# A change to a kernel

A Trainium2 kernel in raw Bass. Each change is traced through the code before it is run; then its result is given, and at the end why.

## The inputs

From the reference program:

~~~python
kernel_name = 'mk_macaron_d1_jaxref_r4_9f0356'
~~~

The reference program's inputs, by name, type and shape:

~~~text
L0_attn_x: float32 [4, 512, 512]
L0_attn_W_qkvz: float32 [512, 12288]
L0_attn_W_ba: float32 [512, 64]
L0_attn_conv_w: float32 [8192, 4]
L0_attn_dt_bias: float32 [32]
L0_attn_A_log: float32 [32]
L0_attn_norm_w: float32 [128]
L0_attn_W_out: float32 [4096, 512]
L0_ffn_gate_cp: float32 [8134]
L0_ffn_up_cp: float32 [8134]
L0_ffn_down_cp: float32 [8134]
~~~

## The kernel

This version passes the check below. Parts that the changes do not touch are left out, as marked.

~~~python
from contextlib import ExitStack
import numpy as np
import concourse.bass as bass
from concourse import mybir
F32 = mybir.dt.float32
F16 = mybir.dt.float16
F32R = mybir.dt.float32r
BF16 = mybir.dt.bfloat16
U8 = mybir.dt.uint8
I32 = mybir.dt.int32
ALU = mybir.AluOpType
ACT = mybir.ActivationFunctionType
P = 128
B, S, H = 4, 512, 512
TOK = B * S
HB = H // P
NK, NV, R = 16, 32, 2
# ... lines 18 to 258 left out
def spline_phase(nc, geo, wts, sums_in, taps_in, phase_in, gpow_in, dpow_in, gmask_in, dmask_in, gsum_in, dsum_in, cst_in):
# ... lines 260 to 262 left out
    with ExitStack() as ctx:
# ... lines 264 to 298 left out
        with nc.Block() as block:
# ... lines 300 to 318 left out
            def _(dve):
# ... lines 320 to 325 left out
                def cubics(tap, phi, out, n, reach):
                    a1, a2, e, g, c1, c2, c3 = (t[:, 0:n] for t in work)
                    p0, p1, p2, p3 = (tap[:, k, :] for k in range(4))
# ... lines 329 to 1078 left out
K_U, Q_U, V0_U, V1_U, Z0_U, Z1_U = range(6)
UNIT_COL = [D, 0, 2 * D, 3 * D, 4 * D, 5 * D]
PART = HEADCOL // 3
STEPS = 2 * LEVELS
# ... lines 1083 to 1085 left out
def attn_phase(nc, w_qkvz, conv_w, norm_w, w_out, cst_in, cst16_in, resid, x_hi, x_lo, gate_dram, decay_dram, y_dram):
    with ExitStack() as ctx:
# ... lines 1088 to 1153 left out
        names = ["l_taps", "l_wo", "l_gates", "l_gb", "l_kq", "l_v", "l_z",
                 "s_proj", "s_z", "s_ss", "s_ktr", "s_dg", "s_g", "s_kq", "s_p", "s_t", "s_e", "s_t1", "s_v", "s_y", "s_u", "s_o", "s_gtr", "s_w",
                 "a_tap", "a_th", "a_thz", "a_ssk", "a_sq", "a_kn", "a_knT", "a_ex", "a_hi", "a_t", "a_t1", "a_v", "a_d", "a_sqo", "a_gt",
# ... lines 1157 to 1168 left out
        def wait(eng, name, value):
            value += AHEAD.get(name, 0)
            if value > 0:
                eng.wait_ge(sems[name], value)
# ... lines 1173 to 1233 left out
        def pe_pass(pe):
# ... lines 1235 to 1237 left out
            for j, has_delta, has_prep, behind, ends in slots():
                par = j % 2
                def bank_free(u, j):
                    if u == K_U:
                        wait(pe, "d_conv", 4 * j - 1)
                    if u == Q_U:
                        wait(pe, "d_conv", 4 * j)
                    if u == Z0_U:
                        wait(pe, "d_conv", 4 * j + 1 if has_prep else 4 * j - 1)
                    if u == Z1_U:
                        wait(pe, "d_conv", 4 * j + 2 if has_prep else 4 * j)
# ... lines 1249 to 1253 left out
                def proj_part(u, first, end, i=j):
                    if first == 0:
                        unit = i if u >= Z0_U else i + 1
                        if unit % B == 0:
                            if u >= Z0_U:
                                wait(pe, "p_z", unit // B + 1)
                            else:
                                wait(pe, "p_w", 2 * (unit // B) + (1 if u in (K_U, Q_U) else 2))
                        bank_free(u, i)
                    tok = (i if u >= Z0_U else i + 1) % B * S
# ... lines 1264 to 1267 left out
                    if end == 3 * HB:
                        own["s_z" if u >= Z0_U else "s_proj"].up(last)
                def proj(u, hbs, i=j):
                    proj_part(u, 3 * hbs[0], 3 * hbs[-1] + 3, i)
                def gate_part(u, first, end):
# ... lines 1273 to 1276 left out
                    for k in range(first, end):
                        c, hb = k // (3 * HB), k % (3 * HB) // 3
                        tok = j % B * S + (2 * (u - Z0_U) + c) * P
# ... lines 1280 to 1284 left out
                def turn_gated(h, of):
                    wait(pe, "p_gt", R * of + h + 1)
                    if h == 0:
                        wait(pe, "d_aqk", R * (j + 1))
                    else:
                        wait(pe, "d_lo", R * of + h)
                    for c in range(CH):
                        last = nc.tensor.transpose(ch(psM, c), gated_of(h)[:, c, :], ident)
                    own["s_gtr"].up(last)
                def out_product(c, of):
                    if of % B == 0 and c == 0:
                        wait(pe, "p_wo", R * (of // B + 1))
                    if c > 0:
                        wait(pe, "d_y", WPROD * of + c)
                    else:
                        wait(pe, "d_lo", R * (of + 1))
                    out = out_bank[:]
                    for h in range(R):
                        mm(out, ch(gt_hi[:, h], c), wo_hi[:, h, :], h == 0, False)
                        mm(out, ch(gt_hi[:, h], c), wo_lo[:, h, :], False, False)
                        last = mm(out, ch(gt_lo[:, h], c), wo_hi[:, h, :], False, h == R - 1)
                    own["s_w"].up(last)
                def sums():
                    wait(pe, "a_sq", j + 1)
                    wait(pe, "d_ss", j)
                    for c in range(CH):
                        last = mm(psS[:, c:c + 1], ch(sq[:, 1], c), ones[:, 0:1])
                    own["s_ss"].up(last)
                def turn_k():
                    wait(pe, "p_silu", 3 * j + 1)
                    wait(pe, "d_silu", j)
                    if has_delta:
                        wait(pe, "d_aqk", 2 * j + 2)
                    if behind:
                        wait(pe, "d_y", WPROD * j)
                    for c in range(CH):
                        last = nc.tensor.transpose(ch(psM, c), ch(cv_k, c), ident)
                    own["s_ktr"].up(last)
                def turn_kn():
                    wait(pe, "a_kn", j + 1)
                    for c in range(CH):
                        last = nc.tensor.transpose(ch(psM, c), kn[:, c, :], ident)
                    own["s_ktr"].up(last)
                def decay(i):
                    wait(pe, "p_gm", R * j + i + 1)
                    if i == 0:
                        wait(pe, "a_knT", j + 1)
                    else:
                        wait(pe, "a_ex", R * j + i)
                    hi, lo = (gm[:, k].rearrange("p c t -> p (c t)") for k in range(2))
                    mm(psM[:], sums_r[:], hi, True, False)
                    own["s_dg"].up(mm(psM[:], sums_r[:], lo, False, True))
                def gram_of(i):
                    wait(pe, "a_knT", i)
                    for c in range(CH):
                        last = mm(ch(psG, c), ch(knT, c), ch(knT, c))
                    own["s_g"].up(last)
                def kq_of(i):
                    wait(pe, "a_ex", R * i)
                    wait(pe, "p_silu", 3 * i - 1)
                    for c in range(CH):
                        last = mm(ch(psM, c), ch(knT, c), ch(cv_q, c))
                    own["s_kq"].up(last)
                def level_0(i, g):
                    wait(pe, "p_t0", R * i + g + 1)
                    if g == 0:
                        wait(pe, "d_nl", R * (i + 1))
                    else:
                        wait(pe, "a_sqo", R * i)
                        wait(pe, "d_gate", R * i)
                    mm(psT[g][:, S:2 * S], ident16, pm0[:, g])
                    for c in range(CH):
                        last = nc.tensor.matmul(ch(psT[g], c), ch(pm0[:, g], c), ident16, start=(c == 0), stop=True, skip_group_check=True)
                    own["s_t"].up(last)
                def parts(u, first, end, i=j):
                    return lambda: proj_part(u, first, end, i)
                fill = {s: [] for s in range(STEPS + 2)}
                gap = {g: [] for g in range(3 * CH)}
                def gates_in(u, first, end):
                    return lambda: gate_part(u, first, end)
                if has_delta:
                    fill[2].append(lambda: level_0(j, 1))
# ... lines 1367 to 1387 stand in the diff
                    fill[15] += [parts(V0_U, 4, 9), sums]
                    gap[0].append(parts(V0_U, 9, 12))
                    gap[1].append(lambda: gram_of(j + 1))
                    gap[2].append(lambda: decay(0))
                    gap[3].append(parts(V1_U, 0, 4))
                    gap[4] += [lambda: decay(1), parts(V1_U, 4, 5)]
                    gap[5].append(parts(V1_U, 5, 9))
                    gap[6].append(parts(V1_U, 9, 12))
                    gap[10] += [lambda: level_0(j + 1, 0), lambda: kq_of(j + 1)]
                    if j + 2 < UNITS:
                        gap[6].append(parts(K_U, 0, 1, j + 1))
                        gap[7].append(parts(K_U, 1, 5, j + 1))
                        gap[8].append(parts(K_U, 5, 7, j + 1))
                        gap[9].append(parts(K_U, 7, 12, j + 1))
                if not has_delta:
                    proj(K_U, range(HB))
                    proj_part(Q_U, 0, 9)
                for s in range(R, STEPS):
                    g, level = s % R, s // R
                    if has_delta:
                        if level == 1:
                            wait(pe, "a_hi", R * j + g + 1)
                            wait(pe, "a_sqo", R * j - 1 + g)
                            wait(pe, "d_gate", R * j)
                        wait(pe, "a_t", STEPS * j + s - R + 1)
                        for c in range(CH):
                            last = mm(ch(psP, c), ch(nlhi[:, g], c), ch(t16[:, g, 0], c))
                        own["s_p"].up(last)
                    for task in fill[s]:
                        task()
                    if has_delta:
                        wait(pe, "d_p", PSTEPS * j + s - R + 1)
                        for c in range(CH):
                            nc.tensor.matmul(half_of(ch(psT[g], c), level, 0), ch(t16[:, g, 1], c), half_of(ch(pm[:, g], c), level, 0),
                                             start=False, stop=True, skip_group_check=True)
                            last = nc.tensor.matmul(half_of(ch(psT[g], CH + c), level, 1), ch(pm[:, g], c),
                                                    half_of(ch(t16[:, g, 1], c), level, 1),
                                                    start=False, stop=True, skip_group_check=True)
                        own["s_t"].up(last)
                def residual(g):
                    wait(pe, "a_t", STEPS * (j + 1) - R + g + 1)
                    wait(pe, "p_lo", R * j + g + 1)
                    if g == 1:
                        wait(pe, "d_e", R * j + 1)
                    for c in range(CH):
                        mm(ch(psP, c), ch(nlhi[:, g], c), ch(t16[:, g, 0], c), True, False)
                        last = mm(ch(psP, c), ch(nllo[:, g], c), ch(t16[:, g, 0], c), False, True)
                    own["s_e"].up(last)
                def newton(g):
                    wait(pe, "d_e", R * j + g + 1)
                    for c in range(CH):
                        last = mm(ch(psT[g], c), ch(pm[:, g], c), ch(t16[:, g, 1], c))
                    own["s_t1"].up(last)
                if has_delta:
                    residual(0)
                for task in fill[STEPS]:
                    task()
                if has_delta:
                    residual(1)
                    newton(0)
                for task in fill[STEPS + 1]:
                    task()
                if has_delta:
                    newton(1)
                if has_prep:
                    turn_kn()
                    wait(pe, "d_ss", j + 1)
                if has_delta:
                    wait(pe, "d_silu", j)
                    wait(pe, "p_silu", 3 * j)
                    wait(pe, "a_t1", R * j + 1)
                def turn_v(c):
                    for h in range(R):
                        last = nc.tensor.matmul(psV[:, h, :], cv_v[:, par, h, c * P:(c + 1) * P], ident, start=h == 0, stop=True,
                                                is_transpose=True, skip_group_check=True)
                    return last
                for c in range(CH):
                    if has_delta:
                        if c == 0:
                            own["s_v"].up(turn_v(0))
# ... lines 1468 to 1502 left out
                if has_prep:
                    if j + 2 < UNITS:
                        proj_part(Q_U, 0, 9, j + 1)
                if ends:
                    for h in range(R):
                        turn_gated(h, j)
# ... lines 1509 to 1511 left out
        def act_pass(act):
            own = counters("a_")
            A = nc.scalar.activation
            for j, has_delta, has_prep, behind, ends in slots():
# ... lines 1516 to 1519 left out
                def tap(u, j=j):
                    wait(act, "s_proj", 4 * j + u + 1)
                    if u == Q_U and has_delta:
                        wait(act, "s_kq", j + 1)
                        wait(act, "p_qg", R * (j + 1))
                    if u == V0_U:
                        wait(act, "s_o", j)
                    own["a_tap"].up(A(conv_out(u), unit_bank[u][:], ACT.Copy, scale=cw[(j + 1) // B % 2][:, u, 3:4]))
                def tanh(u, i=j):
                    if u == K_U:
                        wait(act, "d_silu", i)
                    elif u == Q_U:
                        wait(act, "p_silu", 3 * i)
                    elif i >= 0:
                        wait(act, "d_z", 2 * i + u - 1)
                    else:
                        wait(act, "p_silu", 3 * i + u - 1)
                    wait(act, "d_conv", 4 * i + u + 1)
                    own["a_th"].up(A(th[:, u % 2, :], conv_out(u, i), ACT.Tanh, scale=0.5))
                def tanh_z(u):
                    if has_prep:
                        wait(act, "p_silu", 3 * j + u - 3)
                    elif u == Z0_U:
                        wait(act, "d_silu", j)
                    else:
                        wait(act, "p_silu", 3 * j)
                    wait(act, "s_z", 2 * j + u - 3)
                    own["a_thz"].up(A(th[:, u % 2, :], unit_bank[u][:], ACT.Tanh, scale=0.5))
                def square_q():
                    wait(act, "p_silu", 3 * j + 2)
                    wait(act, "s_ss", j)
                    own["a_sq"].up(A(sq[:, 1, :], conv_out(Q_U), ACT.Square))
                def square_k():
                    wait(act, "s_ktr", 2 * j + 1)
                    wait(act, "p_rk", 2 * j)
                    if has_delta:
                        wait(act, "p_ks", j + 1)
                    for c in range(CH):
                        last = A(kn[:, c, :], ch(psM, c), ACT.Square, scale=0.5 * D ** -0.5, accum_out=ss[:, c:c + 1])
                    own["a_ssk"].up(last)
                def scale_k():
                    wait(act, "p_rk", 2 * j + 1)
                    wait(act, "a_ssk", j + 1)
                    for c in range(CH):
                        last = A(kn[:, c, :], ch(psM, c), ACT.Copy, scale=scale[:, nxt, c:c + 1])
                    own["a_kn"].up(last)
                def copy_knT():
                    wait(act, "s_ktr", 2 * j + 2)
                    if has_delta:
                        wait(act, "p_kg", R * (j + 1))
                    own["a_knT"].up(A(knT[:], psM[:], ACT.Copy, scale=-1.0))
                def decay(i):
                    wait(act, "s_dg", R * j + i + 1)
                    if i == 0 and not has_delta:
                        wait(act, "p_z", 1)
                    elif i == 0 and kh + 1 < NK and j % B >= B - 2:
                        wait(act, "p_w", 2 * (kh + 1) + j % B - B + 3)
                    if has_delta:
                        wait(act, "d_aqk", R * (j + 1))
                    own["a_ex"].up(A(e2[:, i, :], psM[:], ACT.Exp))
                def high(i, g):
                    wait(act, "p_diag", R * i + g + 1)
                    own["a_hi"].up(A(nlhi[:, g, :], nl[:, g, :], ACT.Copy))
                def copy_t(i, s):
                    wait(act, "s_t", STEPS * i + s + 1)
                    if s < R:
                        own["a_t"].up(A(t16[:, s % R].rearrange("p a t -> p (a t)"), psT[s % R][:], ACT.Copy))
                    else:
                        own["a_t"].up(A(grown(t16[:, s % R].rearrange("p a t -> p (a t)"), s // R), grown(psT[s % R], s // R), ACT.Copy))
                def squares(h):
                    wait(act, "s_o", j + 1)
                    wait(act, "p_fr", j)
                    if h < R - 1:
                        wait(act, "d_gate", R * j + h + 1)
                    for c in range(CH):
                        last = A(osq[:, h, c * P:(c + 1) * P], ch(psO[h], c), ACT.Square, scale=2 * D ** -0.5, accum_out=sso[:, h, c:c + 1])
                    own["a_sqo"].up(last)
                def gated(of, h):
                    wait(act, "s_w", WPROD * of)
                    wait(act, "s_gtr", R * of + h + 1)
                    own["a_gt"].up(A(gt_hi[:, h, :], out_bank[:], ACT.Copy, scale=nw[:, 0:1]))
                steps = {s: [] for s in range(R, STEPS + 1)}
                if has_prep and not has_delta:
# ... lines 1603 to 1614 stand in the diff
                    steps[9].append(lambda: tanh_z(Z0_U))
                if has_prep:
                    steps[12].append(square_k)
                    steps[14].append(square_q)
                if has_delta:
                    steps[14].append(lambda: tanh_z(Z1_U))
                for s in range(R, STEPS + 1):
                    if has_delta and s < STEPS:
                        copy_t(j, s)
                    for task in steps[s]:
                        task()
                def inverse_out(g):
                    wait(act, "s_t1", R * j + g + 1)
                    own["a_t1"].up(A(t1[:, g, :], psT[g][:, 0:512], ACT.Copy))
                if has_delta:
                    inverse_out(0)
                if has_prep:
                    scale_k()
                if has_delta:
                    inverse_out(1)
                for c in range(CH):
                    if has_delta:
                        wait(act, "s_v", CH * j + c + 1)
                        own["a_v"].up(A(vp, psV, ACT.Copy))
                    if has_prep:
                        if c == 0:
                            copy_knT()
                        if c == 1:
                            decay(0)
                        if c == 3 and j + 2 < UNITS:
                            tap(K_U, j + 1)
                    if has_delta:
                        wait(act, "s_y", CH * j + c + 1)
                        for h in range(R):
                            own["a_d"].up(A(delta[:, h, :], ch(psY, h), ACT.Copy, scale=gcur[:, 2, at + c, h:h + 1]))
                    if has_prep:
                        if c == 0:
                            tap(V0_U)
                        if c == 1:
                            decay(1)
                            tanh(V0_U)
                        if c == 2:
                            tap(V1_U)
                            for g in range(R):
                                high(j + 1, g)
                if has_prep:
                    copy_t(j + 1, 0)
                if has_delta:
                    for h in reversed(range(R)):
                        squares(h)
                if has_prep:
                    copy_t(j + 1, 1)
                if ends:
                    for h in range(R):
                        gated(j, h)
            finish(act, own)
        def dve_pass(dve):
            own = counters("d_")
            V = nc.vector
            link = own["d_link"]
            def chain(ins):
                link.up(ins)
                dve.wait_ge(link.sem, link.n)
            for j, has_delta, has_prep, behind, ends in slots():
                nxt = (j + 1) % 2
                def conv_out(u):
                    return (cv_k[:], cv_q[:], cv_v[:, nxt, 0, :], cv_v[:, nxt, 1, :])[u]
                def conv(u, taps, j=j):
                    if 1 in taps:
                        wait(dve, "a_tap", 4 * j + u + 1)
                    out = conv_out(u)
                    for s in taps:
                        ins = V.scalar_tensor_tensor(out[:, s:S], unit_bank[u][:, 0:S - s], cw[(j + 1) // B % 2][:, u, 3 - s:4 - s],
                                                     out[:, s:S], ALU.mult, ALU.add)
                        if s == 3:
                            own["d_conv"].up(ins)
                        else:
                            chain(ins)
                def silu(u):
                    wait(dve, "a_th", 4 * j + u + 1)
                    own["d_silu"].up(V.scalar_tensor_tensor(conv_out(u), th[:, u % 2, :], 1.0, conv_out(u), ALU.add, ALU.mult))
                def silu_z(u):
                    wait(dve, "a_thz", 2 * j + u - 3)
                    wait(dve, "s_gtr", R * j)
                    own["d_z"].up(V.scalar_tensor_tensor(cv_z[:, u - Z0_U, :], th[:, u % 2, :], 1.0, unit_bank[u][:], ALU.add, ALU.mult))
                def sums():
                    wait(dve, "s_ss", j + 1)
                    wait(dve, "p_rk", 2 * j)
# ... lines 1703 to 1708 stand in the diff
                    if i % B == 0:
                        wait(dve, "l_gates", 16 * (i // B + 1))
                    own_gates, at = gates_of(i)
                    wait(dve, "p_ex", R * (i - 1) + h + 1)
                    wait(dve, "p_lo", R * i)
                    for c in range(CH):
                        last = V.scalar_tensor_tensor(ch(nl[:, h], c), ch(e2[:, h], c), own_gates[:, 1, at + c, h:h + 1], ch(psG, c),
                                                      ALU.mult, ALU.mult)
                    own["d_nl"].up(last)
                def low(h, of):
                    wait(dve, "a_gt", R * of + h + 1)
                    wait(dve, "s_dg", R * j if has_prep else R * (j - 1))
                    own["d_lo"].up(V.scalar_tensor_tensor(gt_lo[:, h, :], out_bank[:], nw[:, 0:1], gt_hi[:, h, :], ALU.mult, ALU.subtract))
                def out_add(c, of):
                    wait(dve, "s_w", WPROD * of + c + 1)
                    row = resid[:, of % B * CH + c, :]
                    own["d_y"].up(V.tensor_tensor(row, out_bank[:], row, ALU.add))
                steps = {s: [] for s in range(STEPS)}
                if has_prep and has_delta:
# ... lines 1728 to 1744 stand in the diff
                    if has_delta:
                        g, level = s % R, s // R
                        wait(dve, "s_p", PSTEPS * j + s - R + 1)
                        mask = cst16[:, C16_LEVEL + (level - 1) * P:C16_LEVEL + level * P]
                        own["d_p"].up(V.tensor_tensor(pm[:, g].rearrange("p (c t) -> p c t", c=CH), psP[:].rearrange("p (c t) -> p c t", c=CH),
                                                      mask.unsqueeze(1).to_broadcast([P, CH, P]), ALU.mult))
                    for task in steps[s]:
                        task()
                if has_delta:
                    for g in range(R):
                        wait(dve, "s_e", R * j + g + 1)
                        own["d_e"].up(V.tensor_tensor(pm[:, g].rearrange("p (c t) -> p c t", c=CH), psP[:].rearrange("p (c t) -> p c t", c=CH),
                                                      two16.unsqueeze(1).to_broadcast([P, CH, P]), ALU.add))
                if has_prep:
                    sums()
                if has_delta:
                    silu_z(Z1_U)
                for c in range(CH):
                    if has_delta and c < CH - 1:
                        wait(dve, "s_u", (CH - 1) * j + c + 1)
                        wait(dve, "p_dcy", j + 1)
                        for h in range(R):
                            if c == 0:
                                ins = V.tensor_copy(state[:, h, :], ch(psU, h))
                            else:
                                ins = V.scalar_tensor_tensor(state[:, h, :], state[:, h, :], dcy[:, h, c:c + 1], ch(psU, h), ALU.mult, ALU.add)
                            own["d_s"].up(ins)
                        wait(dve, "d_s", own["d_s"].n)
                    if has_prep:
                        if c == 0:
                            conv(V0_U, (1, 2, 3))
                        if c == 1:
                            silu(V0_U)
                            for h in range(R):
                                minus_l(j + 1, h)
                        if c == 2:
                            conv(V1_U, (1, 2, 3))
                        if c == 3 and j + 2 < UNITS:
                            conv(K_U, (1,), j + 1)
                if has_delta:
                    for h in range(R):
                        if h == 0:
                            wait(dve, "s_o", j + 1)
                        else:
                            wait(dve, "a_sqo", R * j + h)
                        own["d_gate"].up(V.tensor_tensor(gated_of(h), psO[h].rearrange("p (c v) -> p c v", c=CH), gated_of(h), ALU.mult))
                if has_prep and j + 2 < UNITS:
                    conv(K_U, (2,), j + 1)
                if ends:
                    for h in range(R):
                        low(h, j)
                    for c in range(WPROD):
                        out_add(c, j)
            finish(dve, own)
        def pool_pass(pool):
            own = counters("p_")
            G = nc.gpsimd
            link = own["p_link"]
            def chain(ins):
                link.up(ins)
                pool.wait_ge(link.sem, link.n)
            def split_part(kh, part, hbs=range(HB)):
                wait(pool, ("l_kq", "l_v", "l_z")[part], 16 * (kh + 1))
                if part < 2:
                    wait(pool, "l_taps", 48 * (kh + 1))
                    if kh > 0:
                        wait(pool, "s_proj", 4 * (kh * B - 2) + 2 + 2 * part)
                    G.tensor_copy(cw[kh % 2][:, 2 * part:2 * part + 2, :], cw_raw[:, 2 * part:2 * part + 2, :])
                else:
                    wait(pool, "s_z", 2 * B * kh)
                at = slice(part * PART, (part + 1) * PART)
                rows = slice(hbs[0], hbs[-1] + 1)
                raw = w_raw2 if part == (1 if kh == 0 else 2) else w_raw
                chain(G.tensor_copy(w_hi[:, rows, at], raw[:, rows]))
                ins = G.tensor_tensor(w_lo[:, rows, at], raw[:, rows], w_hi[:, rows, at], ALU.subtract)
                if hbs[-1] == HB - 1:
                    own["p_w" if part < 2 else "p_z"].up(ins)
            def split_wo(kh, h):
                wait(pool, "l_wo", 16 * (kh + 1))
                wait(pool, "s_w", WPROD * kh * B)
                chain(G.tensor_copy(wo_hi[:, h], wo_raw[:, h]))
                own["p_wo"].up(G.tensor_tensor(wo_lo[:, h], wo_raw[:, h], wo_hi[:, h], ALU.subtract))
            for j, has_delta, has_prep, behind, ends in slots():
                nxt, kh = (j + 1) % 2, j // B
                gcur, b_at = gates_of(j)
                def out_scale(of):
                    wait(pool, "a_sqo", R * (of + 1))
# ... lines 1832 to 1840 left out
                def silu(u, j=j):
                    wait(pool, "a_th", 4 * j + u + 1)
                    x = {K_U: cv_k[:], Q_U: cv_q[:], V1_U: cv_v[:, (j + 1) % 2, 1, :]}[u]
# ... lines 1844 to 1848 left out
                if has_delta:
# ... lines 1850 to 1857 left out
                    if behind:
# ... lines 1859 to 1862 left out
                if has_prep:
                    silu(K_U)
# ... lines 1865 to 1867 left out
                if has_prep and has_delta and (j + 1) % B == 0:
# ... lines 1869 to 1880 left out
                if has_prep:
                    silu(Q_U)
# ... lines 1883 to 2050 left out
~~~

## The check

Each version is built for the chip and then run in the instruction-level simulator with its race detector on. The run must end, and the outputs must be finite and agree with the reference within bounds. A version can fail by a data race, a semaphore race, a deadlock, NaN or inf, wrong values, a read of memory that it has not written, or a refusal by the build. The simulator fills memory that was never written with NaN and refuses most reads of bytes that still belong to an earlier tile. The race detector takes semaphore waits and drains, with what follows from them, as order. Queue order serves between TensorE's matmuls and transposes, except in the row-tile case below; on another engine it does not order a compute instruction's write after an earlier compute instruction's read, whatever the distance. It also counts as data races, when nothing orders them, two engines on one PSUM bank and 32-partition quadrant, reads included; two matmuls from different row tiles of one tiling mode into one bank and quadrant; and two Pool instructions in which different Q7 cores both read or both write the same 16 partitions, the cores being counted from each operand's start partition. A wait on an engine's compute instruction covers its earlier compute instructions. Most reads of SBUF or PSUM bytes last written under another tensor's name are refused, padding included.

## Change 1, to the kernel above

~~~diff
--- before.py
+++ after.py
@@ -1367,21 +1367,25 @@
                 if has_prep:
                     fill[2].append(parts(Q_U, 9, 12))
                 if has_delta:
-                    fill[3].append(gates_in(Z0_U, 0, 7))
-                    fill[4].append(gates_in(Z0_U, 7, 14))
-                    fill[5].append(gates_in(Z0_U, 14, 17))
-                    fill[6].append(gates_in(Z0_U, 17, 19))
-                    fill[7].append(gates_in(Z0_U, 19, 24))
+                    fill[3].append(gates_in(Z0_U, 0, 5))
+                    fill[4].append(gates_in(Z0_U, 5, 10))
+                    fill[5].append(gates_in(Z0_U, 10, 15))
                 if behind:
                     for h in range(R):
-                        fill[5 + h].append(lambda h=h: turn_gated(h, j - 1))
+                        fill[4 + 2 * h].append(lambda h=h: turn_gated(h, j - 1))
+                if has_delta:
+                    fill[6].append(gates_in(Z0_U, 15, 17))
+                    fill[7].append(gates_in(Z0_U, 17, 21))
+                    fill[8].append(gates_in(Z0_U, 21, 24))
+                    fill[9].append(gates_in(Z1_U, 0, 4))
+                    fill[10].append(gates_in(Z1_U, 4, 8))
+                if behind:
                     for c in range(WPROD):
                         fill[7 + c].append(lambda c=c: out_product(c, j - 1))
                 if has_delta:
-                    fill[10].append(gates_in(Z1_U, 0, 4))
-                    fill[11].append(gates_in(Z1_U, 4, 12))
-                    fill[12].append(gates_in(Z1_U, 12, 16))
-                    fill[13].append(gates_in(Z1_U, 16, 24))
+                    fill[11].append(gates_in(Z1_U, 8, 14))
+                    fill[12].append(gates_in(Z1_U, 14, 17))
+                    fill[13].append(gates_in(Z1_U, 17, 24))
                 if has_prep:
                     fill[12].append(turn_k)
                     fill[14].append(parts(V0_U, 0, 4))
@@ -1603,12 +1607,12 @@
                     steps[2].append(lambda: tap(K_U))
                 if has_delta:
                     steps[2].append(lambda: tanh(V1_U, j - 1))
-                if has_prep:
-                    steps[3].append(lambda: tap(Q_U))
-                    steps[4].append(lambda: tanh(K_U))
                 if behind:
                     for h in range(R):
-                        steps[4 + h].append(lambda h=h: gated(j - 1, h))
+                        steps[3 + 2 * h].append(lambda h=h: gated(j - 1, h))
+                if has_prep:
+                    steps[4].append(lambda: tap(Q_U))
+                    steps[6].append(lambda: tanh(K_U))
                 if has_prep:
                     steps[9].append(lambda: tanh(Q_U))
                 if has_delta:
@@ -1703,6 +1707,7 @@
                     own["d_ss"].up(V.tensor_scalar(ss[:, CH:2 * CH], psS, 0.25 / D, EPS_RMS, ALU.mult, ALU.add))
                 def qk(h):
                     wait(dve, "s_kq", j + 1)
+                    wait(dve, "a_sqo", R * j)
                     own["d_aqk"].up(V.scalar_tensor_tensor(aqk[:, h, :], psM[:], -1.0, e2[:, h, :], ALU.mult, ALU.mult))
                 def minus_l(i, h):
                     wait(dve, "s_g", i + 1)
@@ -1728,17 +1733,19 @@
                     steps[2].append(lambda: conv(K_U, (3,)))
                 if has_delta:
                     for h in range(R):
-                        steps[3 + h].append(lambda h=h: qk(h))
+                        steps[2 + h].append(lambda h=h: qk(h))
                 if has_prep and not has_delta:
                     steps[3].append(lambda: conv(K_U, (1, 2, 3)))
                 if behind:
                     for h in range(R):
                         steps[5 + h].append(lambda h=h: low(h, j - 1))
+                if has_prep:
+                    steps[7].append(lambda: conv(Q_U, (1, 2)))
+                if behind:
                     for c in range(WPROD):
                         steps[7 + c].append(lambda c=c: out_add(c, j - 1))
                 if has_prep:
-                    for i in range(3):
-                        steps[7 + i].append(lambda i=i: conv(Q_U, (i + 1,)))
+                    steps[8].append(lambda: conv(Q_U, (3,)))
                 if has_delta:
                     steps[11].append(lambda: silu_z(Z0_U))
                 for s in range(R, STEPS):
~~~

### Trace

1. The hunks in order.
- PE fills: Z0 gate parts are recut over fills 3 to 8 and Z1 parts over 9 to 13. `turn_gated` moves from `fill[5 + h]` to `fill[4 + 2 * h]`, that is 4 and 6. `out_product` stays in 7 to 10. Touched: the Z banks, psM/out_bank, `s_gtr`, `s_z`.
- ACT steps: `gated` moves from 4, 5 to 3, 5; `tap(Q_U)` from 3 to 4; `tanh(K_U)` from 4 to 6. Touched: gt_hi, cv_q, th[:, 0], `a_gt`, `a_tap`, `a_th`.
- DVE `qk`: a new wait on `a_sqo`, R*j.
- DVE steps: `qk` moves from 3, 4 to 2, 3. The three Q convolution taps go from 7, 8, 9 to (1, 2) in 7 and (3) in 8. Touched: aqk, psM, cv_q, `d_aqk`, `d_conv`.

2. The frame for every deadlock question. `fill[15]` together with `fill[STEPS + 1]` fits STEPS = 14.
- PE step s waits `a_t` at STEPS*j+s-1, which is ACT's copy_t(s-2). It then raises `s_p`, runs fill[s], waits d_p(s) and raises s_t(s).
- ACT runs copy_t(s), which needs s_t(s), and then steps[s].
- DVE runs d_p(s), which needs s_p(s), and then steps[s].

So fill[s] may wait on ACT steps up to s-1 and on DVE steps up to s. ACT steps[s] may wait on fill[s+1], because PE step s+1 needs only copy_t(s-1).

3. Are the gate parts still a whole cover? Z0: 0-5, 5-10, 10-15, 15-17, 17-21, 21-24. Z1: 0-4, 4-8, 8-14, 14-17, 17-24. Both run through 0..23 once, in rising fills. The loop `for k in range(first, end)` derives c and hb from k, so a cut inside a chunk does not change the addressing. The matmul lines and the `s_z` line of `gate_part` are left out. Old cuts such as 7, 17 and 19 were not chunk boundaries either, so nothing printed ties a cut to one.

4. Does Z1 start too early? It now starts in fill[9]. `bank_free` for Z1 waits `d_conv` 4*j+2, the finish of the Q convolution. That finish now stands in DVE steps[8], behind out_add(1), which needs the `s_w` of fill[8]. PE passes fill[8] before fill[9], and DVE steps[8] needs no later PE work. No cycle arises. Whether gate_part calls bank_free is in the omitted lines.

5. Z0's end moves from fill[7] to fill[8]. `tanh_z(Z0_U)` in ACT steps[9] waits `s_z` 2*j+1, so it comes after that fill. Z1 still ends in fill[13], ahead of ACT steps[14].

6. The gated chain, middle trip j = 5, of = 4, R = 2.
- fill[4]: turn_gated(0) waits `p_gt` 9 and `d_aqk` 12. Both qk calls stand in DVE steps 2 and 3, so they are reachable.
- ACT steps[3]: gated(0) waits `s_gtr` 9, which fill[4] raises. PE step 4 needs only copy_t(2), already issued.
- DVE steps[5]: low(0) waits `a_gt` 9, from ACT steps[3].
- fill[6]: turn_gated(1) waits `d_lo` 9, from DVE steps[5].
- ACT steps[5]: gated(1) waits `s_gtr` 10, from fill[6], and PE step 6 needs only copy_t(4).
- DVE steps[6]: low(1) waits `a_gt` 10, after its own d_p(6).
- fill[7]: out_product(0) waits `d_lo` 10.

The chain closes without a cycle. psM is rewritten only after the reads: `d_aqk` before turn_gated(0), `d_lo` before turn_gated(1) and before out_product(0). No two engines therefore meet on its bank.

7. Can Pool hold `p_gt` back behind tanh(K)? Pool's silu(K) waits `a_th` 4*j+1, and that tanh is now in ACT steps[6], behind gated(0) in steps[3]. If `p_gt` came after silu(K) on Pool, the result would be a cycle. The printed frame of pool_pass has an `if behind:` block ahead of `silu(K_U)`, and unit j-1's `p_gt` would fit there. The block's body is left out, so no fault can be shown here.

8. `tap(Q_U)` now comes after gated(0). It waits `s_proj` 4*j+2 (fill[2]), `s_kq` and `p_qg` R*(j+1). It formerly stood ahead of gated on the same queue, so its conditions did not need gated. Its data waits are unchanged, and being later exposes no new read. DVE conv(Q, (1, 2)) in steps[7] waits `a_tap` 4*j+2, which ACT steps[4] gives. PE's fill[7] out_product does not wait on that convolution.

9. Does the Q convolution lose an order? conv(Q, (1, 2)) runs `chain` after each of its two taps, so each update waits for the one before. Tap 3 in steps[8] follows the chained wait and raises `d_conv` once. tanh(Q) in ACT steps[9] waits that count. In steps[7] DVE finishes the convolution and then out_add(0) waits the `s_w` of fill[7]; in fill[8] out_product(1) waits that `d_y`. Nothing is circular.

10. tanh(K) in steps[6]: it waits `d_silu` j and `d_conv` 4*j+1, from DVE steps[2]. The next user of th[:, 0] is tanh_z(Z0) in steps[9], which waits `p_silu` 3*j+1. `turn_k` in fill[12] and square_k in ACT steps[12] come later. The `a_th` order V1, K, Q is kept.

11. qk one step earlier: what does it read and overwrite? psM was written by kq_of, awaited through `s_kq` j+1. e2 was written by ACT before that, since kq_of waits `a_ex` R*i. The aqk write must follow the PE's reads in slot j-1. The `s_p` at step 2 covers all earlier PE instructions, so those are over.

12. What did step 3 additionally give? At s = 3, PE waits `a_sqo` R*j-1+1 = R*j; at s = 2 only R*j-1. The last square of the previous unit, writing `osq`, would thus be uncovered at step 2. The allocation of osq is not printed, so an overlap with aqk is possible. The new `wait(dve, "a_sqo", R * j)` restores exactly that count. `a_hi` likewise falls from R*j+2 to R*j+1; it concerns nlhi and nl, which qk does not touch.

13. Can this new wait hang? squares of slot j-1 need `s_o` j, `p_fr`, and for h = 0 the `d_gate` raised by DVE before slot j. ACT issues both before copy_t(j, 1), independent of DVE steps[2]. At j = 0 the base count is 0; any offset lies in AHEAD, which is not shown.

14. End trips. At j = -1 no delta runs: taps, tanh(K) and the Q convolution keep their relative order, and K's convolution in steps[3] still follows tap(K). In the last slot without prep, the `ends` tail is unchanged.

15. Weighing: no printed line yields a cycle, an unordered access or a wrong index. The riskiest new access is the earlier aqk write in DVE steps[2], closed by `wait(dve, "a_sqo", R * j)` together with `s_p`. The remaining risk is a deadlock through Pool's hidden order of `p_gt` against silu(K). The forecast is a pass.

Verdict before the run: it passes the check (chance of passing: 82 in 100).

### Result

The version passed the check. It also gave the right result on a Trainium2 chip.

## Why change 1 passed

A near version failed with a data race:

~~~text
RaceCondition: Single-core race (core 0)
WRITE(at_aqk) without proper synchronization with prior op WRITE(at_aqk) which is Activation instruction #334, but this WRITE is only synchronized with Activation instructions through #333.
Prior Instruction I-10531 : ACT Activation wait:S[at_d_gate]>=1 out=[dt.float32@at_aqk_set:[[1024, 128], [1, 128]], dt.float32@at_sso_set:[[8, 128], [1, 1]]] in=[dt.float32@at_inv1_set+512:[[1024, 128], [1, 128]], 0, 0.1767766952966369, 0] func=ActivationFunctionType.Square 
[cut]
~~~

From that version to this one:

~~~diff
--- before.py
+++ after.py
@@ -1708,4 +1708,5 @@
                 def qk(h):
                     wait(dve, "s_kq", j + 1)
+                    wait(dve, "a_sqo", R * j)
                     own["d_aqk"].up(V.scalar_tensor_tensor(aqk[:, h, :], psM[:], -1.0, e2[:, h, :], ALU.mult, ALU.mult))
                 def minus_l(i, h):
~~~

The place most easily broken is the earlier `qk`. `steps[3 + h]` became `steps[2 + h]`, so qk(0) writes `aqk` after the `s_p` of step 2 instead of step 3.

On PE, step 2 (g = 0) waits `a_sqo` only to `R * j - 1 + g` = R*j-1. That covers squares(1), which runs first because of `reversed(range(R))`, but not squares(0). Before the move, PE's step 3 wait (g = 1) reached R*j and protected `aqk` through `s_p`.

The line `wait(dve, "a_sqo", R * j)` gives that count back directly. The near version differs by this line alone. Its message reports a write of `at_aqk` unordered with ACT #334, I-10531, a `Square` with `wait:S[at_d_gate]>=1` that also writes `at_aqk`. That is the wait squares(0) makes for unit 0, and the unshifted outputs fit c = 0. Being ordered only through #333 fits an order that ends with squares(1).

The message does not print the later instruction; likely it is qk(0) of unit 1. The code gives the counts; the message shows that the square's output lies in `at_aqk`.

The trace in hindsight. Step 12 decided it: it recounted R*j against R*j-1 and tied the new wait to the squares. It could only guess that `osq` overlaps `aqk`; the near version's message confirms that.

Step 9 has one false sentence: "In steps[7] DVE finishes the convolution". Only taps 1 and 2 stand there; tap 3 is in `steps[8]`, after out_add(1). Its conclusion survives, since out_add(0) still needs only the `s_w` of fill[7].

Steps 3, 4 and 7 leaned on left-out lines: `gate_part`, and where Pool raises `p_gt` relative to `silu(K_U)`. The pass settles the feared deadlock for the check, and the chip run gave the right result. Step 13 left AHEAD open; the wait value 1 for unit 0 in the message fits no offset on `d_gate`, but it does not show the offset on `a_sqo`, which is the count that step 13 asked about.

To carry over. When an instruction moves one pipeline step earlier, recount every wait it inherited through another engine's semaphore at the new step, for each buffer it writes, including buffers that may share its bytes under another variable name.
